# A change to a kernel

A Trainium2 kernel in raw Bass. Each change is traced through the code before it is run; then its result is given, and at the end why.

## The inputs

From the reference program:

~~~python
kernel_name = 'mk_seq_postln_d1_jaxref_r4_17ef04'
~~~

The reference program's inputs, by name, type and shape:

~~~text
L0_attn_x: float32 [32, 512, 256]
L0_attn_Wk: float32 [256, 256]
L0_attn_Wv: float32 [256, 256]
L0_attn_Wr: float32 [256, 256]
L0_attn_Wo: float32 [256, 256]
L0_attn_spatial_decay: float32 [256]
L0_attn_spatial_first: float32 [256]
L0_attn_mix_k: float32 [256]
L0_attn_mix_v: float32 [256]
L0_attn_mix_r: float32 [256]
L0_ffn_attention_mask: float32 [4, 1, 1024, 1024]
L0_ffn_position_ids: int32 [4, 1024]
L0_ffn_router_w: float32 [256, 1]
L0_ffn_router_b: float32 [1]
L0_ffn_wq: float32 [256, 256]
L0_ffn_wk: float32 [256, 256]
L0_ffn_wv: float32 [256, 256]
L0_ffn_wo: float32 [256, 256]
L0_ffn_w1: float32 [256, 1024]
L0_ffn_w2: float32 [1024, 256]
L0_ffn_ln1: float32 [256]
L0_ffn_ln2: float32 [256]
~~~

## The kernel

This version passes the check below. Parts that the changes do not touch are left out, as marked.

~~~python
import concourse.bass as bass
from concourse import mybir
from contextlib import ExitStack
import numpy as np
def rwkv_then_selected_block_kernel(nc, x_tok, x_chan, w_attn, columns, mask_rows, positions,
                                    router_w, router_b, w_qk, w_v, w_o, w_up, w_down,
                                    out):
    fp32 = mybir.dt.float32
    i32 = mybir.dt.int32
    u32 = mybir.dt.uint32
    ALU = mybir.AluOpType
    ACT = mybir.ActivationFunctionType
    AX = mybir.AxisListType
    P = 128
    B, T, C = x_tok.shape
    CC = C // P
    TJ = T // P
    HALF = C // 4
# ... lines 19 to 22 left out
    K = T // 8
    KC = K - 1
    NP = B // 2
    H, HD = 16, 16
    F = w_up.shape[1]
    FC = F // P
    GP = 2
    NG = NP // GP
# ... lines 31 to 35 left out
    MAGIC = 12582912.0
    NEG = -3.0e38
    ctx = ExitStack()
    with ctx:
        def sb(name, shape, dt=fp32):
            return ctx.enter_context(nc.sbuf_tensor(name, shape, dt))
        def sem(name):
            return ctx.enter_context(nc.semaphore(name))
        wa = sb("wa", [P, 4, CC, C])
# ... lines 45 to 52 stand in the diff
        gains = cols[:, 2 * CC:4 * CC].rearrange("p (a c) -> p a c", c=CC)
        mix = cols[:, 4 * CC:4 * CC + 3]
        euw = sb("euw", [P, 2, CC])
        ewb = sb("ewb", [P, CC, T])
# ... lines 57 to 64 stand in the diff
        stats_all = sb("stats_all", [P, B, TJ, 7])
# ... lines 66 to 72 stand in the diff
            n = 1
            for s in shape:
                n *= s
            a = arena[:, top[0]:top[0] + n]
            top[0] += n
            assert top[0] <= ARENA, top[0]
            if len(shape) == 2:
                a = a.rearrange("p (a b) -> p a b", b=shape[1])
            elif len(shape) == 3:
                a = a.rearrange("p (a b c) -> p a b c", b=shape[1], c=shape[2])
            return a
        def both(*shape):
            return [place(*shape), place(*shape)]
        xs = [place(T) for _ in range(4)]
        xc = [place(CC, T) for _ in range(4)]
        xm = both(3, T)
        xt = [place(TJ, C) for _ in range(RING)]
        ek = both(CC, T)
        er = both(CC, T)
        ekv = place(CC, T)
        ab = both(2 * CC, T)
        aa = [x[:, 0:CC, :] for x in ab]
        bb = [x[:, CC:2 * CC, :] for x in ab]
        ld = both(CC, T)
        gg = both(CC, T)
        junk = place(TJ, C)
        diff = place(T)
        st6 = both(TJ, 6)
# ... lines 101 to 106 stand in the diff
        topv = sb("topv", [B, K])
        topi = sb("topi", [B, K], u32)
        topf = sb("topf", [B, K])
        ones = sb("ones", [B, P])
        slots4 = sb("slots4", [B, 4, K])
        bcol = sb("bcol", [P, 3])
        bcol_i = sb("bcol_i", [P, 1], i32)
        sel = sb("sel", [P, 4, NP])
        row_i = sb("row_i", [P, NP], i32)
# ... lines 116 to 123 left out
        tcol = sb("tcol", [P, TJ])
# ... lines 125 to 127 left out
        fst = sb("fst", [P, 2, GP, 10])
        dtick = sb("dtick", [P, 1])
        top[0] = 0
        xsel = place(NP, C)
        x1 = place(NP, C)
        mall = place(NP, K)
        after_mall = top[0]
        ib = place(NP, 2 * K)
        oh = place(NP, TJ, P)
        mrow = [place(T) for _ in range(RING)]
        mrt = both(TJ, P)
        squares = both(C)
        spread = place(4, 512)
        assert top[0] <= ARENA - 4224
        top[0] = ARENA - 4224
        pr = both(H, K)
        vblk = [place(2, H // 2 * 34) for _ in range(RING)]
        top[0] = after_mall
# ... lines 146 to 153 stand in the diff
        rtmp = place(2 * C)
        qT = both(CC, P)
        kblk = [place(CC, 2 * P) for _ in range(2)]
        sc = place(H, K)
        mx = both(H)
        pT = both(H // 2, P)
# ... lines 160 to 169 stand in the diff
        row_out = [sem(f"row_out{p}") for p in range(4)]
        w_in = sem("w_in")
        w2_in = sem("w2_in")
        small_in = sem("small_in")
        edges_zero = sem("edges_zero")
        ident_made = sem("ident_made")
        consts_made = sem("consts_made")
        eu_made = sem("eu_made")
        ewb_made = sem("ewb_made")
# ... lines 179 to 228 left out
        sin_done = sem("sin_done")
        x_made = sem("x_made")
        ssq_done = sem("ssq_done")
# ... lines 232 to 236 left out
        mall_done = sem("mall_done")
# ... lines 238 to 251 left out
        mx_done = sem("mx_done")
        sub_done = sem("sub_done")
        exp_done = sem("exp_done")
        p_turned = sem("p_turned")
        pT_done = sem("pT_done")
        pv_ready = sem("pv_ready")
        rd_done = sem("rd_done")
        o_done = sem("o_done")
        o_turned = sem("o_turned")
# ... lines 261 to 266 stand in the diff
        hn2_made = sem("hn2_made")
        hn2_turned = sem("hn2_turned")
        h2T_done = sem("h2T_done")
        up_ready = sem("up_ready")
        gelu_done = sem("gelu_done")
        dn_ready = sem("dn_ready")
        x2_done = sem("x2_done")
        x2_read = sem("x2_read")
        x2_weighted = sem("x2_weighted")
        fbn_done = sem("fbn_done")
        fag_done = sem("fag_done")
        fvar_done = sem("fvar_done")
        fpow_done = sem("fpow_done")
# ... lines 280 to 286 stand in the diff
        out_v = out.rearrange("b (p j) c -> b p j c", j=TJ)
        out_rows = out.rearrange("b t c -> (b t) c")
        def rstd_of(tile, at):
            return tile[:, at.n:at.n + 1] if isinstance(at.n, int) else tile[:, bass.ts(at.n, 1)]
        def pair_at(g, i):
            return slice(GP * g.n + i, GP * g.n + i + 1) if isinstance(g.n, int) else bass.ds(g.n * GP + i, 1)
        def first_part_over(eng):
            for k in range(RING):
                eng.wait_ge(row_out[k], 16 * (B // RING))
        block = ctx.enter_context(nc.Block())
        DEPTH = 3
        def periods(eng, period):
            for k in range(RING):
                period(At(0, k))
            with eng.Fori(1, B // RING) as i:
                for k in range(RING):
                    period(At(i, k))
            for k in range(DEPTH):
                period(At(B // RING, k))
        class At:
            def __init__(self, i, k, ring=RING):
                self.i, self.k, self.ring = i + k // ring, k % ring, ring
                self.n = self.i * ring + self.k
                self.par, self.turn = self.k % 2, self.i * (ring // 2) + self.k // 2
            def back(self, d):
                return At(self.i, self.k - d, self.ring)
            def exists(self):
                return not isinstance(self.n, int) or 0 <= self.n < B
            def below(self, count):
                return not isinstance(self.n, int) or self.n < count
            def is_pair(self, back):
                return not isinstance(self.n, int) or 0 <= self.n - back < NP
            def had(self, d):
                return not isinstance(self.n, int) or self.n >= d
        def pairs(eng, period):
            for k in range(RING):
                period(At(0, k))
            with eng.Fori(1, NP // RING - 1) as i:
                for k in range(RING):
                    period(At(i, k))
            for k in range(RING + 4):
                period(At(NP // RING - 1, k))
        def by_twos(eng, count, step):
            for k in range(2):
                step(At(0, k, 2))
            with eng.Fori(1, count // 2 - 1) as i:
                for k in range(2):
                    step(At(i, k, 2))
            for k in range(2):
                step(At(count // 2 - 1, k, 2))
        def ahead(eng, period):
            for k in range(RING):
                period(At(0, k))
            with eng.Fori(1, NP // RING - 1) as i:
                for k in range(RING):
                    period(At(i, k))
            for k in range(RING):
                period(At(NP // RING - 1, k))
        def plain(eng, step):
            for k in range(RING):
                step(At(0, k))
            with eng.Fori(1, NP // RING) as i:
                for k in range(RING):
                    step(At(i, k))
        @block.sync
        def _(sp):
            sp.dma_start(cols[:, :], columns).then_inc(small_in, 16)
            sp.dma_start(rwb[:, :], router_w.rearrange("(a c) -> a c", a=1).to_broadcast([P, C])).then_inc(small_in, 16)
            sp.dma_start(ptok[:, :, :], positions.rearrange("(b t) a -> b (t a)", b=MB)[:, 0:T].rearrange("b (p j) -> p b j", j=TJ)).then_inc(pos_in, 16)
            sp.dma_start(rbb[:, :], router_b.rearrange("(a c) -> a c", a=1).to_broadcast([P, 1])).then_inc(small_in, 16)
            def load_channels(s):
                if s.had(RING):
                    sp.wait_ge(r_ready, s.n - (RING - 1))
                else:
                    sp.wait_ge(edges_zero, 2 * RING)
                sp.dma_start(xs[s.k][0:HALF, 1:T], x_chan[s.n, 0:HALF, 0:T - 1]).then_inc(chan_in[s.k], 16)
                sp.dma_start(xs[s.k][HALF:P, 0:T - 1], x_chan[s.n, HALF:P, 1:T]).then_inc(chan_in[s.k], 16)
                sp.dma_start(xc[s.k][:, :, :], chan_v[s.n]).then_inc(chan_in[s.k], 16)
            def load_tokens(s):
                if s.had(RING):
                    sp.wait_ge(row_out[s.k], 16 * s.i)
                sp.dma_start(xt[s.k][:, :, :], tok_v[s.n]).then_inc(tok_in[s.k], 16)
            def period(at):
                if at.back(-2).exists():
                    load_channels(at.back(-2))
                if at.exists():
                    load_tokens(at)
            load_channels(At(0, 0))
            sp.dma_start(wa[:, :, :, :], w_attn.rearrange("m (c p) o -> p m c o", p=P)).then_inc(w_in, 16)
# ... lines 376 to 388 stand in the diff
            g.memset(ident[:, :], 0.0).then_inc(ident_made, 1)
            pool.wait_ge(ident_made, 1)
# ... lines 391 to 397 stand in the diff
            g.iota(bcol_i[:, :], pattern=[[0, 1]], base=0, channel_multiplier=1).then_inc(b_iota, 1)
            for d in range(HD // 2):
                g.memset(inv[:, d:d + 1], float(1.0 / np.float32(10000.0) ** np.float32(2.0 * d / HD))).then_inc(inv_made, 1)
            g.memset(blk[:, :], 0.25).then_inc(blk_made, 1)
            pool.wait_ge(blk_made, 1)
            g.affine_select(out=blk[:, :], in_=blk[:, :], compare_op=ALU.is_ge, fill=0.0, base=0,
                            pattern=[[-HD, P // HD]], channel_multiplier=1).then_inc(blk_made, 1)
            pool.wait_ge(blk_made, 2)
            g.affine_select(out=blk[:, :], in_=blk[:, :], compare_op=ALU.is_ge, fill=0.0, base=HD - 1,
                            pattern=[[HD, P // HD]], channel_multiplier=-1).then_inc(blk_made, 1)
            pool.wait_ge(consts_made, 5)
            pool.wait_ge(small_in, 3 * 16)
# ... lines 410 to 416 stand in the diff
                    pool.wait_ge(r_ready, s.n - 1)
                g.tensor_tensor(diff[:, :], xc[s.k][:, 0, :], xs[s.k][:, :], ALU.subtract).then_inc(diff_made, 1)
                wait_apart(diff_made, s.n + 1)
                for m in range(3):
                    last = g.tensor_scalar(xm[s.par][:, m, :], diff[:, :], mix[:, m:m + 1], 0.0, ALU.mult, ALU.add)
                last.then_inc(scaled, 1)
            def mixes_of(s):
                pool.wait_ge(scaled, s.n + 1)
                for m in range(3):
                    last = g.tensor_tensor(xm[s.par][:, m, :], xm[s.par][:, m, :], xs[s.k][:, :], ALU.add)
                last.then_inc(mixed, 1)
            def log_sum_of(s):
                pool.wait_ge(ls_done, s.n + 1)
                g.tensor_tensor(ld[s.par][:, :, :], ld[s.par][:, :, :], er[s.par][:, :, :], ALU.add).then_inc(sum_done, 1)
            def scale_of(s):
# ... lines 432 to 434 left out
                g.tensor_tensor(stat[s.par][:, :, S1:S2 + 1], stat[s.par][:, :, VE:VN + 1], mhalf[:, 0:2 * TJ].rearrange("p (j a) -> p j a", a=2), ALU.pow).then_inc(s2_done, 1)
            differences_of(At(0, 0))
            mixes_of(At(0, 0))
# ... lines 438 to 447 left out
            for k in range(RING):
                period(At(0, k))
            with pool.Fori(1, B // RING - 1) as i:
                for k in range(RING):
                    period(At(i, k))
            for k in range(RING + DEPTH):
                period(At(B // RING - 1, k))
            def store_group(n):
                pool.wait_ge(outr_done, n + 1)
                for q in range(GP * n, GP * (n + 1)):
                    g.indirect_dma_start(out_rows, bass.IndirectOffsetOnAxis(ap=row_i[:, q:q + 1], axis=0),
                                         outr[:, q, :], None).then_inc(scattered, 16)
            pool.wait_ge(idx_ready, 2)
            first_part_over(pool)
            for q in range(NP):
                g.indirect_dma_start(xsel[:, q, :], None, out_rows,
                                     bass.IndirectOffsetOnAxis(ap=row_i[:, q:q + 1], axis=0)).then_inc(rows_in, 16)
            for q in range(NP):
                if q >= RING:
# ... lines 467 to 475 stand in the diff
                if g_ >= 1:
                    store_group(g_ - 1)
            store_group(NG - 1)
            pool.wait_ge(scattered, 16 * NP)
        @block.tensor
        def _(pe):
            mm = nc.tensor.matmul
            def projections(s):
                pe.wait_ge(mixed, s.n + 1)
                for m, ps, ready, used in ((0, psK, k_ready, ek_done), (1, psV, v_ready, ekv_done), (2, psR, r_ready, er_done)):
                    if s.had(1):
                        pe.wait_ge(used, s.n)
                    for o in range(CC):
                        for c in range(CC):
                            rhs = xm[s.par][:, m, :] if c == 0 else xc[s.k][:, c, :]
                            last = mm(ps[:, o, :], wa[:, m, c, o * P:(o + 1) * P], rhs, start=(c == 0), stop=(c == CC - 1))
                    last.then_inc(ready, 1)
            def outputs(s):
# ... lines 494 to 496 left out
                for j in range(TJ):
                    for c in range(CC):
                        last = mm(psY[:, j, :], gg[s.par][:, c, j * P:(j + 1) * P], wa[:, 3, c, :], start=(c == 0), stop=(c == CC - 1))
# ... lines 500 to 509 left out
            pe.wait_ge(consts_made, 5)
            pe.wait_ge(y_added, B)
            for j in range(TJ):
                last = nc.tensor.transpose(ps[0:B, 7, j * P:(j + 1) * P], weights[:, j * B:(j + 1) * B], ident[:, :])
            last.then_inc(w_turned, 1)
            def slots_turn(i):
                for h in range(2):
                    last = mm(ps[h * K:(h + 1) * K, 5 + i // 2, i * NP:(i + 1) * NP], slots4[:, i, :], ident[0:B, h:B:2], start=True, stop=True)
# ... lines 518 to 521 left out
            for i in range(4):
                pe.wait_ge(spread_made, i + 1)
                mm(ps[:, i, :], ones[:, :], spread[0:B, i, :], start=True, stop=True).then_inc(ib_ready, 1)
# ... lines 525 to 527 left out
            def pick_values(at):
# ... lines 529 to 531 left out
                for j in range(TJ):
                    last = mm(ps[:, 6 + at.par, 0:4], oh[:, at.n, j, :], tokval[:, 2 * at.n:2 * at.n + 2, j, :],
                              start=(j == 0), stop=(j == TJ - 1))
                last.then_inc(values_picked, 1)
            def mask_turn(at):
# ... lines 537 to 539 left out
                for j in range(TJ):
                    last = nc.tensor.transpose(ps[:, at.par, j * P:(j + 1) * P],
                                               mrow[at.k].rearrange("p (q j) -> p j q", j=TJ)[:, j, :], ident[:, :])
                last.then_inc(mt_turned, 1)
            def mask_pick(at):
                pe.wait_ge(mt_copied, at.n + 1)
                if at.had(2):
                    pe.wait_ge(mall_done, at.n - 1)
                for j in range(TJ):
                    last = mm(ps[:, 2 + at.par, 0:P], mrt[at.par][:, j, :], oh[:, at.n, j, :], start=(j == 0), stop=(j == TJ - 1))
                last.then_inc(mm_done, 1)
            for q in range(NP):
                pick_values(At(q // RING, q % RING))
            pe.wait_ge(ib_copied, 4)
            mask_turn(At(0, 0))
            def mask_period(at):
                if at.back(-1).below(NP):
# ... lines 557 to 559 left out
            def project_qk(at):
# ... lines 561 to 563 left out
                for c in range(CC):
                    last = mm(ps[:, 7, :], hnT[at.par][:, c, :], wqk[:, c, :], start=(c == 0), stop=(c == CC - 1))
                last.then_inc(qk_ready, 1)
            def project_v(at):
                if at.had(3):
                    pe.wait_ge(o_done, at.n - 2)
                for c in range(CC):
                    last = mm(ps[:, 4, 0:C], hnT[at.par][:, c, :], wv[:, c, :], start=(c == 0), stop=(c == CC - 1))
# ... lines 572 to 594 left out
            def scores(at):
# ... lines 596 to 599 left out
                for b in range(2):
                    for c in range(CC):
                        for t in range(4):
                            rows = slice(32 * t, 32 * t + 32)
                            keys = kblk[at.par][rows, c, :].rearrange("p (h k) -> p h k", h=2)
                            last = mm(ps[b * K:(b + 1) * K, t, c * P:(c + 1) * P].rearrange("p (h k) -> p h k", h=2),
# ... lines 606 to 613 left out
            def values(at, v_before):
                pe.wait_ge(pT_done, at.n + 1)
                pe.wait_ge(vblk_done, v_before)
                for b in range(2):
                    for hp in range(H // 2):
                        last = mm(ps[b * K:(b + 1) * K, 4, hp * 34:(hp + 1) * 34], pT[at.par][:, hp % 4 * CC + hp // 4, b * K:(b + 1) * K],
                                  vblk[at.k][:, b, hp * 34:(hp + 1) * 34], start=True, stop=True)
                last.then_inc(pv_ready, 1)
            def project_o(at):
                pe.wait_ge(oT_done, at.n + 1)
                for c in range(CC):
                    last = mm(ps[:, 6, 0:C], oT[at.par][:, c, :], wo[:, c, :], start=(c == 0), stop=(c == CC - 1))
# ... lines 626 to 632 left out
            def att_period(at):
                if at.below(NP):
# ... lines 635 to 637 left out
                if at.below(NP):
# ... lines 639 to 641 left out
                if at.back(-1).below(NP):
                    hn_turn(at.back(-1))
                if at.is_pair(1):
                    scores(at.back(1))
                if at.below(NP):
                    qk_turn(at, at.n + 2 if at.back(-1).below(NP) else NP)
                if at.is_pair(4):
                    hn2_turn(at.back(4), at.n + 1 if at.below(NP) else NP)
                if at.is_pair(2):
                    values(at.back(2), at.n + 1 if at.below(NP) else NP)
                if at.is_pair(4):
# ... lines 653 to 685 stand in the diff
        def _(act):
            a = nc.scalar
            a.preload_act_table_set("natural_log_exp_and_others")
            act.wait_ge(small_in, 3 * 16)
            a.activation(euw[:, :, :], uw, ACT.Exp, scale=1.0 / T).then_inc(eu_made, 1)
            act.wait_ge(consts_made, 5)
            def exp_k_of(s):
                act.wait_ge(k_ready, s.n + 1)
                if s.had(2):
# ... lines 695 to 712 left out
            def rows_of(s):
                act.wait_ge(nm_done, s.n + 1)
                for j in range(TJ):
# ... lines 716 to 737 left out
            a.activation(trg[:, :, :, :].rearrange("p a n d -> p (a n d)"), trn[:, :, :].rearrange("p a n -> p (a n)"), ACT.Sin).then_inc(sin_done, 1)
# ... lines 739 to 744 left out
            def square_of(at):
                act.wait_ge(x_made, at.n + 1)
                if at.had(2):
                    act.wait_ge(ssq_done, at.n - 1)
                a.activation(squares[at.par], xsel[:, at.n, :], ACT.Square, accum_out=rstd_of(ssq, at)).then_inc(ssq_done, 1)
# ... lines 750 to 753 left out
            act.wait_ge(ssq_done, NP)
            a.activation(rstd[:, :], ssq[:, :], ACT.Ln, scale=1.0 / C, bias=lnbias[:, 1:2]).then_inc(rstd_done, 1)
# ... lines 756 to 764 left out
            def v_copy(at):
# ... lines 766 to 768 left out
                for b in range(2):
                    for h in range(2):
                        dst = vblk[at.k][h * K:(h + 1) * K, b, :].rearrange("p (n d) -> p n d", d=34)[:, :, h * HD:(h + 1) * HD]
                        src = ps[b * K:(b + 1) * K, 4, 0:C].rearrange("p (n d) -> p n d", d=2 * HD)[:, :, h * HD:(h + 1) * HD]
                        last = a.activation(dst, src, ACT.Copy)
# ... lines 774 to 794 left out
            def oT_copy(at):
# ... lines 796 to 798 left out
                a.activation(oT[at.par].rearrange("p c k -> p (c k)"), ps[:, 6, 0:C], ACT.Copy).then_inc(oT_done, 1)
            def norm2_of(at):
# ... lines 801 to 803 left out
                a.activation(norm2[at.par][:, 1:2], norm2[at.par][:, 0:1], ACT.Ln, scale=1.0 / C, bias=lnbias[:, 1:2]).then_inc(ln2_done, 1)
                act.wait_ge(ln2_done, at.n + 1)
                a.activation(norm2[at.par][:, 2:3], norm2[at.par][:, 1:2], ACT.Exp, scale=-0.5).then_inc(rstd2_done, 1)
            def h2T_copy(at):
                act.wait_ge(hn2_turned, at.n + 1)
                for c in range(CC):
                    last = a.activation(h2T[:, c, bass.ts(at.n, P)], ps[:, 7, c * P:(c + 1) * P], ACT.Copy, scale=gains[:, 1, c:c + 1])
                last.then_inc(h2T_done, 1)
            def att_period(at):
# ... lines 813 to 816 left out
                if at.below(NP):
# ... lines 818 to 820 left out
                if at.back(-1).below(NP):
                    hnT_copy(at.back(-1))
                if at.below(NP):
                    q_copy(at)
                    k_copy(at)
                if at.is_pair(4):
                    h2T_copy(at.back(4))
                if at.is_pair(1):
                    exp_p(at.back(1))
            hnT_copy(At(0, 0))
            act.wait_ge(bm_made, 1)
            act.wait_ge(zeros_made, 3 * RING + 2)
            pairs(act, att_period)
# ... lines 834 to 840 stand in the diff
            by_twos(act, NG, gelu_of)
        @block.vector
        def _(dve):
            v = nc.vector
            for k in range(RING):
                v.memset(xs[k][0:HALF, 0:1], 0.0).then_inc(edges_zero, 1)
                v.memset(xs[k][HALF:P, T - 1:T], 0.0).then_inc(edges_zero, 1)
            v.memset(ewb[:, :, :], 1.0).then_inc(ewb_made, 1)
# ... lines 849 to 852 left out
            v.tensor_scalar(bcol[:, 1:2], bcol[:, 0:1], float(T), None, ALU.mult)
            v.tensor_scalar(bcol[:, 2:3], bcol[:, 0:1], float(MB - 1), 2048.0, ALU.min, ALU.mult)
            for j in range(TJ):
                v.tensor_scalar(tcol[:, j:j + 1], bcol[:, 0:1], float(TJ), float(j), ALU.mult, ALU.add)
            dve.wait_ge(pos_in, 16)
            v.tensor_copy(tokval[:, 0:MB, :, 1], ptok[:, :, :])
            v.tensor_copy(tokval[:, MB:B, :, 1], ptok[:, MB - 1, :].unsqueeze(1).to_broadcast([P, B - MB, TJ])).then_inc(b_made, 1)
# ... lines 860 to 863 left out
            for c in range(CC):
                v.tensor_scalar(ewb[:, c, :], ewb[:, c, :], euw[:, 1, c:c + 1], None, ALU.mult).then_inc(ewb_made, 1)
# ... lines 866 to 869 left out
            v.tensor_scalar(rwb[:, :], rwb[:, :], rwst[:, 6:7], None, ALU.subtract).then_inc(rw_chain, 1)
            dve.wait_ge(rw_chain, 3)
            dve.wait_ge(ewb_made, 1 + CC)
            def recurrence_of(s):
# ... lines 874 to 876 left out
                v.tensor_tensor(ekv[:, :, :], ek[par][:, :, :], psV[:, :, :], ALU.mult).then_inc(ekv_done, 1)
# ... lines 878 to 881 left out
                for c in range(CC):
                    v.tensor_tensor_scan(bb[par][:, c, 1:T], ewb[:, c, 0:T - 1], ek[par][:, c, 0:T - 1], 0.0, ALU.mult, ALU.add)
                dve.wait_ge(ekv_done, s.n + 1)
                for c in range(CC):
                    last = v.tensor_tensor_scan(aa[par][:, c, 1:T], ewb[:, c, 0:T - 1], ekv[:, c, 0:T - 1], 0.0, ALU.mult, ALU.add)
                last.then_inc(scan_done, 1)
                dve.wait_ge(scan_done, s.n + 1)
                for c in range(CC):
                    last = v.scalar_tensor_tensor(bb[par][:, c, :], ek[par][:, c, :], euw[:, 0, c:c + 1], bb[par][:, c, :], ALU.mult, ALU.add)
                last.then_inc(den_done, 1)
                for c in range(CC):
                    last = v.scalar_tensor_tensor(aa[par][:, c, :], ekv[:, c, :], euw[:, 0, c:c + 1], aa[par][:, c, :], ALU.mult, ALU.add)
# ... lines 894 to 897 left out
            def gate_of(s):
# ... lines 899 to 903 left out
                for c in range(CC):
                    last = v.tensor_tensor(gg[par][:, c, :].rearrange("p (j q) -> p q j", j=TJ),
                                           aa[par][:, c, :].rearrange("p (q j) -> p q j", j=TJ),
                                           ld[par][:, c, :].rearrange("p (q j) -> p q j", j=TJ), ALU.mult)
                last.then_inc(g_ready, 1)
            def statistics_of(s):
# ... lines 910 to 912 left out
                v.tensor_tensor(xt[s.k][:, :, :], psY[:, :, :], xt[s.k][:, :, :], ALU.add).then_inc(y_added, 1)
                dve.wait_ge(y_added, s.n + 1)
                for j in range(TJ):
                    last = v.bn_stats(st6[par][:, j, :], xt[s.k][:, j, :])
                last.then_inc(bn_done, 1)
                for j in range(TJ):
                    if j == TJ - 1:
                        dve.wait_ge(bn_done, s.n + 1)
                    v.tensor_tensor_reduce(junk[:, j, :], xt[s.k][:, j, :], rwb[:, :], 1.0, 0.0, ALU.mult, ALU.add,
                                           stat[par][:, j, 2:3])
                for j in range(TJ):
# ... lines 924 to 926 left out
                v.tensor_scalar(stat[par][:, :, VE], stat[par][:, :, VAR], EPS, None, ALU.add)
                v.tensor_scalar(stat[par][:, :, VN], stat[par][:, :, VAR], 1.0 + EPS / 4, EPS * EPS / 4, ALU.mult, ALU.add).then_inc(t2_done, 1)
            def shift_of(s):
                dve.wait_ge(s2_done, s.n + 1)
                v.scalar_tensor_tensor(nm[s.par][:, :], stat[s.par][:, :, MEAN], -1.0, stat[s.par][:, :, S2], ALU.mult, ALU.mult).then_inc(nm_done, 1)
# ... lines 932 to 950 left out
            link(v.tensor_tensor(weights[:, :].rearrange("p (j b) -> p b j", j=TJ), stats_all[:, :, :, DOT], stats_all[:, :, :, S1], ALU.mult))
            v.tensor_scalar(weights[:, :], weights[:, :], rbb[:, 0:1], None, ALU.add).then_inc(w_ready, 1)
            link(v.tensor_tensor(tokval[:, :, :, 0], stats_all[:, :, :, VN], stats_all[:, :, :, S2], ALU.mult))
            link(v.tensor_tensor(tokval[:, :, :, 0], tokval[:, :, :, 0], stats_all[:, :, :, S1], ALU.mult))
            dve.wait_ge(w_turned, 1)
            link(v.tensor_copy(wseq[0][:, :].rearrange("b (p j) -> b j p", j=TJ), ps[0:B, 7, :].rearrange("b (j p) -> b j p", j=TJ)))
            for r in range(K // 8):
                eight = slice(8 * r, 8 * r + 8)
# ... lines 959 to 963 left out
            v.tensor_scalar(slots4[:, 0, :], topf[:, :], bcol[0:B, 1:2], None, ALU.add)
            v.tensor_scalar(slots4[:, 1, :], topf[:, :], 2.0, bcol[0:B, 2:3], ALU.mult, ALU.add).then_inc(idx_listed, 1)
            for i in range(4):
                v.tensor_tensor(spread[0:B, i, :].rearrange("b (n k) -> b n k", k=K), topf[:, :].unsqueeze(1).to_broadcast([B, B // 4, K]),
                                ident[0:B, i * B // 4:(i + 1) * B // 4].unsqueeze(2).to_broadcast([B, B // 4, K]), ALU.mult).then_inc(spread_made, 1)
# ... lines 969 to 971 left out
            link(v.tensor_scalar(slots4[:, 3, :], topv[:, :], topv[:, K - 1:K], -1.0, ALU.is_gt, ALU.mult))
            v.tensor_scalar(slots4[:, 3, :], slots4[:, 3, :], 2.0, None, ALU.add)
# ... lines 974 to 985 left out
            v.tensor_copy(sel[:, 2:4, :].rearrange("p a n -> p (a n)"), ps[:, 6, 2 * NP:4 * NP]).then_inc(sel_made, 1)
            dve.wait_ge(sel_made, 1)
            def one_hot(at):
                v.tensor_tensor(oh[:, at.n, :, :], ib[:, at.n, :].unsqueeze(1).to_broadcast([P, TJ, P]),
                                tcol[:, :].unsqueeze(2).to_broadcast([P, TJ, P]), ALU.is_equal).then_inc(oh_made, 1)
            def keep_values(at):
                dve.wait_ge(values_picked, at.n + 1)
                for b in range(2):
                    block = slice(b * K, (b + 1) * K)
                    last = v.tensor_copy(slotval[block, at.n, :], ps[block, 6 + at.par, 2 * b:2 * b + 2])
                last.then_inc(values_kept, 1)
            def x_of(at):
                dve.wait_ge(rows_in, 16 * NP)
                dve.wait_ge(values_kept, at.n + 1)
                v.tensor_scalar(xsel[:, at.n, :], xsel[:, at.n, :], slotval[:, at.n, 0:1], None, ALU.mult).then_inc(x_made, 1)
            def pick_period(at):
                if at.back(-2).below(NP):
                    one_hot(at.back(-2))
                keep_values(at)
            for i in range(4):
                dve.wait_ge(ib_copied, i + 1)
                if i == 0:
                    one_hot(At(0, 0))
                    one_hot(At(0, 1))
# ... lines 1010 to 1012 left out
            HF = HD // 2
            link(v.tensor_tensor(ang[:, :].rearrange("p (n d) -> p n d", d=HF), slotval[:, :, 1].unsqueeze(2).to_broadcast([P, NP, HF]),
                                 inv[:, :].unsqueeze(1).to_broadcast([P, NP, HF]), ALU.mult))
            v.tensor_scalar(trn[:, 0, :], ang[:, :], TWO_PI_INV, 0.25, ALU.mult, ALU.add)
            link(v.tensor_scalar(trn[:, 1, :], ang[:, :], TWO_PI_INV, None, ALU.mult))
            link(v.tensor_scalar(trn[:, :, :], trn[:, :, :], MAGIC, MAGIC, ALU.add, ALU.subtract))
            trf = trg[:, :, :, :].rearrange("p a n d -> p a (n d)")
            twice = ang[:, :].unsqueeze(1).to_broadcast([P, 2, NP * HF])
            link(v.scalar_tensor_tensor(trf, trn[:, :, :], -C1, twice, ALU.mult, ALU.add))
            link(v.scalar_tensor_tensor(trf, trn[:, :, :], -C2, trf, ALU.mult, ALU.add))
            link(v.scalar_tensor_tensor(trf, trn[:, :, :], -C3, trf, ALU.mult, ALU.add))
            link(v.tensor_scalar(trf[:, 0, :], trf[:, 0, :], HALF_PI, None, ALU.add))
            v.tensor_scalar(trn[:, :, :], trf, PI, -PI, ALU.min, ALU.max).then_inc(ang_ready, 1)
            def mask_keep(at):
                dve.wait_ge(mm_done, at.n + 1)
                for b in range(2):
                    block = slice(b * K, (b + 1) * K)
                    last = v.tensor_copy(mall[block, at.n, :], ps[block, 2 + at.par, block])
                last.then_inc(mall_done, 1)
# ... lines 1032 to 1036 left out
            mask_keep(At(NP // RING, -1))
            dve.wait_ge(rstd_done, 2)
            dve.wait_ge(mall_done, NP)
            dve.wait_ge(sin_done, 1)
            def normed(at):
                if at.had(2):
                    dve.wait_ge(hn_turned, at.n - 1)
                v.tensor_scalar(hn[at.par], xsel[:, at.n, :], rstd_of(rstd, at), None, ALU.mult).then_inc(hn_made, 1)
            def normed2(at):
                dve.wait_ge(rstd2_done, at.n + 1)
                v.tensor_scalar(hn2[at.par], x1[:, at.n, :], norm2[at.par][:, 2:3], None, ALU.mult).then_inc(hn2_made, 1)
            def softmax_in(at):
# ... lines 1049 to 1051 left out
                mask = mall[:, at.n, :].unsqueeze(1).unsqueeze(1).to_broadcast([P, 4, 4, K])
                v.tensor_tensor(sc.rearrange("p (t h) k -> p t h k", t=4), ps[:, 0:4, 0:256].rearrange("p t (h k) -> p t h k", k=K),
                                mask, ALU.add).then_inc(s_done, 1)
# ... lines 1055 to 1057 left out
                v.tensor_tensor(sc[:, :, 0:KC], sc[:, :, 0:KC], mx[at.par].unsqueeze(2).to_broadcast([P, H, KC]),
                                ALU.subtract).then_inc(sub_done, 1)
            def rope(at):
# ... lines 1061 to 1063 left out
                src = ps[:, 7, :].rearrange("p (h a d) -> p h a d", a=2, d=HF)
                dst = rq[at.par].rearrange("p (h a d) -> p h a d", a=2, d=HF)
                tmp = rtmp.rearrange("p (h a d) -> p h a d", a=2, d=HF)
                cos = trg[:, 0, at.n, :].unsqueeze(1)
                sin = trg[:, 1, at.n, :].unsqueeze(1)
                v.tensor_tensor(dst, src, cos.unsqueeze(1).to_broadcast([P, 2 * H, 2, HF]), ALU.mult)
                for half in range(2):
                    last = v.tensor_tensor(tmp[:, :, half, :], src[:, :, 1 - half, :], sin.to_broadcast([P, 2 * H, HF]), ALU.mult)
                last.then_inc(rope_part, 1)
                dve.wait_ge(rope_part, at.n + 1)
                for half, op in ((0, ALU.subtract), (1, ALU.add)):
                    last = v.tensor_tensor(dst[:, :, half, :], dst[:, :, half, :], tmp[:, :, half, :], op)
                last.then_inc(rope_done, 1)
            def output_of(at):
# ... lines 1078 to 1083 left out
                v.tensor_tensor(osb[at.par].rearrange("p (n h d) -> p n h d", h=2, d=HD), o[:, :, 0:32].rearrange("p n (h d) -> p n h d", h=2),
                                rd[at.par].rearrange("p (n h) -> p n h", h=2).unsqueeze(3).to_broadcast([P, H // 2, 2, HD]),
                                ALU.mult).then_inc(o_done, 1)
            def residual(at):
                dve.wait_ge(wo_ready, at.n + 1)
                v.tensor_tensor(x1[:, at.n, :], ps[:, 6, 0:C], xsel[:, at.n, :], ALU.add).then_inc(x1_done, 1)
            def att_period(at):
                if at.below(NP):
                    rope(at)
                if at.back(-2).below(NP):
                    normed(at.back(-2))
                if at.is_pair(4):
                    normed2(at.back(4))
                if at.is_pair(1):
                    softmax_in(at.back(1))
                if at.is_pair(2):
                    output_of(at.back(2))
                if at.is_pair(3):
                    residual(at.back(3))
# ... lines 1103 to 1118 stand in the diff
                last.then_inc(fbn_done, 1)
                dve.wait_ge(fbn_done, g.n + 1)
                v.memset(dtick[:, :], 0.0)
                for i in range(GP):
                    last = v.bn_aggr(f[:, i, 6:8], f[:, i, 0:6])
                last.then_inc(fag_done, 1)
                dve.wait_ge(fag_done, g.n + 1)
                v.tensor_scalar(f[:, :, 8], f[:, :, 7], EPS, None, ALU.add).then_inc(fvar_done, 1)
                dve.wait_ge(fpow_done, g.n + 1)
                for i in range(GP):
# ... lines 1129 to 1135 stand in the diff
    from concourse import mybir as mb
    from concourse.bass_utils import run_bass_kernel_spmd as run
    nc = bacc.Bacc("TRN2", target_bir_lowering=False, num_devices=1)
    x = np.asarray(inputs["L0_attn_x"])
    arrays = {
        "x_tok": x,
        "x_chan": x.transpose(0, 2, 1),
        "w_attn": np.stack([np.asarray(inputs["L0_attn_" + n]).T for n in ("Wk", "Wv", "Wr", "Wo")]),
        "columns": np.concatenate(
# ... lines 1145 to 1150 left out
        "w_qk": np.concatenate([inputs["L0_ffn_wq"], inputs["L0_ffn_wk"]], axis=1),
        "w_v": inputs["L0_ffn_wv"],
        "w_o": inputs["L0_ffn_wo"],
        "w_up": inputs["L0_ffn_w1"],
        "w_down": inputs["L0_ffn_w2"],
# ... lines 1156 to 1161 left out
~~~

## The check

Each version is built for the chip and then run in the instruction-level simulator with its race detector on. The run must end, and the outputs must be finite and agree with the reference within bounds. A version can fail by a data race, a semaphore race, a deadlock, NaN or inf, wrong values, a read of memory that it has not written, or a refusal by the build. The simulator fills memory that was never written with NaN and refuses most reads of bytes that still belong to an earlier tile.

## Change 1, to the kernel above

~~~diff
--- before.py
+++ after.py
@@ -45,8 +45,6 @@
         wqk = sb("wqk", [P, CC, 2 * C])
         wv = sb("wv", [P, CC, C])
         wo = sb("wo", [P, CC, C])
-        wup = sb("wup", [P, CC, F])
-        wdn = sb("wdn", [P, FC, C])
         ident = sb("ident", [P, P])
         cols = sb("cols", [P, 4 * CC + 3])
         uw = cols[:, 0:2 * CC].rearrange("p (a c) -> p a c", c=CC)
@@ -57,8 +55,8 @@
         rwb = sb("rwb", [P, C])
         rwst = sb("rwst", [P, 8])
         rbb = sb("rbb", [P, 1])
-        mhalf = sb("mhalf", [P, 2 * P])
-        phalf = sb("phalf", [P, P])
+        mhalf = sb("mhalf", [P, 2 * TJ])
+        zero_col = sb("zero_col", [P, 1])
         tick = sb("tick", [P, 1])
         lnbias = sb("lnbias", [P, 2])
         MEAN, VAR, DOT, VE, VN, S1, S2 = range(7)
@@ -66,7 +64,7 @@
         weights = sb("weights", [P, TJ * B])
         tokval = sb("tokval", [P, B, TJ, 2])
         ptok = sb("ptok", [P, MB, TJ], i32)
-        ARENA = 34000
+        ARENA = 29400
         arena = sb("arena", [P, ARENA])
         top = [0]
         def place(*shape):
@@ -101,6 +99,16 @@
         stat = both(TJ, 7)
         nm = both(TJ)
         ps = ctx.enter_context(nc.psum_tensor("ps", [P, 8, 512], fp32))
+        half_top = [0]
+        halves = sb("halves", [P, 14336], mybir.dt.float32r)
+        def place_half(a, b):
+            piece = halves[:, half_top[0]:half_top[0] + a * b].rearrange("p (a b) -> p a b", b=b)
+            half_top[0] += a * b
+            return piece
+        wup_hi, wup_lo = place_half(CC, F), place_half(CC, F)
+        wdn_hi, wdn_lo = place_half(FC, C), place_half(FC, C)
+        h2_hi, h2_lo = ([place_half(CC, GP * P), place_half(CC, GP * P)] for _ in range(2))
+        u_hi, u_lo = place_half(FC, GP * P), place_half(FC, GP * P)
         psK, psR, psV = ps[:, 0:2, :], ps[:, 2:4, :], ps[:, 4:6, :]
         psY = ps[:, 6:8, :].rearrange("p a (j c) -> p (a j) c", c=C)
         wseq = [sb("wseq0", [B, T]), sb("wseq1", [B, T])]
@@ -146,8 +154,7 @@
         h2T = place(CC, NP * P)
         hn2 = both(C)
         squares2 = both(C)
-        xshare = place(NP, C)
-        after_shares = top[0]
+        after_kept = top[0]
         hn = both(C)
         hnT = both(CC, P)
         rq = both(2 * C)
@@ -160,10 +167,12 @@
         rd = both(H)
         osb = both(C)
         oT = both(CC, P)
-        assert top[0] <= ARENA - 4224
-        top[0] = after_shares
+        w_stage = place(2048)
+        assert top[0] <= ARENA - 4224, top[0]
+        top[0] = after_kept
         uT = both(FC, GP * P)
         x2 = both(GP, C)
+        share = both(GP, C)
         outr = place(NP, C)
         chan_in = [sem(f"chan_in{p}") for p in range(4)]
         tok_in = [sem(f"tok_in{p}") for p in range(4)]
@@ -261,6 +270,13 @@
         oT_done = sem("oT_done")
         wo_ready = sem("wo_ready")
         x1_done = sem("x1_done")
+        w_staged = sem("w_staged")
+        w_split = sem("w_split")
+        w_rounded = sem("w_rounded")
+        h2_rounded = sem("h2_rounded")
+        h2_split = sem("h2_split")
+        u_rounded = sem("u_rounded")
+        u_split = sem("u_split")
         ssq2_done = sem("ssq2_done")
         ln2_done = sem("ln2_done")
         rstd2_done = sem("rstd2_done")
@@ -280,7 +296,6 @@
         outr_done = sem("outr_done")
         scattered = sem("scattered")
         rows_in = sem("rows_in")
-        shares_made = sem("shares_made")
         mrow_in = [sem(f"mrow_in{k}") for k in range(4)]
         chan_v = x_chan.rearrange("b (c p) t -> b p c t", p=P)
         tok_v = x_tok.rearrange("b (p j) c -> b p j c", j=TJ)
@@ -376,13 +391,18 @@
             load_channels(At(0, 1))
             for k in range(RING):
                 period(At(0, k))
-            for dst, src in ((wqk, w_qk), (wv, w_v), (wo, w_o), (wup, w_up), (wdn, w_down)):
+            for dst, src in ((wqk, w_qk), (wv, w_v), (wo, w_o)):
                 sp.dma_start(dst[:, :, :], src.rearrange("(c p) o -> p c o", p=P)).then_inc(w2_in, 16)
             with sp.Fori(1, B // RING - 1) as i:
                 for k in range(RING):
                     period(At(i, k))
             for k in range(RING):
                 period(At(B // RING - 1, k))
+            sp.wait_ge(mall_done, NP)
+            sp.wait_ge(ssq_done, NP)
+            sp.dma_start(w_stage.rearrange("p (c o) -> p c o", o=F), w_up.rearrange("(c p) o -> p c o", p=P)).then_inc(w_staged, 16)
+            sp.wait_ge(w_split, 1)
+            sp.dma_start(w_stage.rearrange("p (c o) -> p c o", o=C), w_down.rearrange("(c p) o -> p c o", p=P)).then_inc(w_staged, 16)
         @block.gpsimd
         def _(pool):
             g = nc.gpsimd
@@ -391,7 +411,7 @@
             g.affine_select(out=ident[:, :], in_=ident[:, :], compare_op=ALU.not_equal, fill=1.0,
                             base=0, pattern=[[-1, P]], channel_multiplier=1).then_inc(ident_made, 1)
             g.memset(mhalf[:, :], -0.5).then_inc(consts_made, 1)
-            g.memset(phalf[:, :], 0.5).then_inc(consts_made, 1)
+            g.memset(zero_col[:, :], 0.0).then_inc(consts_made, 1)
             g.memset(ones[:, :], 1.0).then_inc(consts_made, 1)
             g.memset(lnbias[:, 0:1], -DEN_EXP * LN2).then_inc(consts_made, 1)
             g.memset(lnbias[:, 1:2], 1e-6).then_inc(consts_made, 1)
@@ -410,7 +430,7 @@
             def wait_apart(semaphore, value):
                 pool.wait_ge(semaphore, value)
                 if not isinstance(value, int):
-                    g.tensor_tensor(tick[:, :], mhalf[:, 0:1], phalf[:, 0:1], ALU.add)
+                    g.tensor_tensor(tick[:, :], mhalf[:, 0:1], zero_col[:, :], ALU.add)
             def differences_of(s):
                 pool.wait_ge(chan_in[s.k], 48 * (s.i + 1))
                 if s.had(2):
@@ -467,9 +487,11 @@
                     pool.wait_ge(mt_turned, q - RING + 1)
                 g.indirect_dma_start(mrow[q % RING], None, mask_rows,
                                      bass.IndirectOffsetOnAxis(ap=msk_i[:, q:q + 1], axis=0)).then_inc(mrow_in[q % RING], 16)
-            pool.wait_ge(x_made, NP)
-            pool.wait_ge(mall_done, NP)
-            g.tensor_tensor(xshare, xsel, sel[:, 3, :].unsqueeze(2).to_broadcast([P, NP, C]), ALU.mult).then_inc(shares_made, 1)
+            for n, (hi, lo) in enumerate(((wup_hi, wup_lo), (wdn_hi, wdn_lo))):
+                pool.wait_ge(w_staged, 16 * (n + 1))
+                g.tensor_copy(hi.rearrange("p c o -> p (c o)"), w_stage).then_inc(w_rounded, 1)
+                pool.wait_ge(w_rounded, n + 1)
+                g.tensor_tensor(lo.rearrange("p c o -> p (c o)"), w_stage, hi.rearrange("p c o -> p (c o)").bitcast(fp32), ALU.subtract).then_inc(w_split, 1)
             for g_ in range(NG):
                 pool.wait_ge(fvar_done, g_ + 1)
                 g.tensor_tensor(fst[:, g_ % 2, :, 9], fst[:, g_ % 2, :, 8], mhalf[:, 0:GP], ALU.pow).then_inc(fpow_done, 1)
@@ -653,33 +675,36 @@
                     pe.wait_ge(h2T_done, at.back(4).n + 1)
                 if at.is_pair(3):
                     project_o(at.back(3))
-            pe.wait_ge(w2_in, 5 * 16)
+            pe.wait_ge(w2_in, 3 * 16)
             hn_turn(At(0, 0))
             pairs(pe, att_period)
             def up(g):
-                pe.wait_ge(h2T_done, GP * (g.n + 1))
+                pe.wait_ge(h2_split, g.n + 1)
                 for k in range(FC // 2):
                     if g.had(1):
                         pe.wait_ge(gelu_done, FC // 2 * (g.n - 1) + k + 1)
                     for h in range(2):
-                        f = 2 * k + h
+                        chunk = slice((2 * k + h) * P, (2 * k + h + 1) * P)
                         for c in range(CC):
-                            last = mm(ps[:, k, h * GP * P:(h + 1) * GP * P], wup[:, c, f * P:(f + 1) * P],
-                                      h2T[:, c, bass.ts(g.n, GP * P)], start=(c == 0), stop=(c == CC - 1))
+                            for t, (w, x) in enumerate(((wup_hi, h2_hi), (wup_hi, h2_lo), (wup_lo, h2_hi))):
+                                last = mm(ps[:, k, h * GP * P:(h + 1) * GP * P], w[:, c, chunk], x[g.par][:, c, :],
+                                          start=(c == 0 and t == 0), stop=(c == CC - 1 and t == 2))
                     last.then_inc(up_ready, 1)
             def down(g):
-                pe.wait_ge(gelu_done, FC // 2 * (g.n + 1))
+                pe.wait_ge(u_split, g.n + 1)
                 if g.had(2):
                     pe.wait_ge(x2_read, g.n - 1)
                 for i in range(GP):
                     for f in range(FC):
-                        last = mm(ps[:, 4 + g.par, i * C:(i + 1) * C], uT[g.par][:, f, i * P:(i + 1) * P], wdn[:, f, :],
-                                  start=(f == 0), stop=(f == FC - 1))
+                        for t, (x, w) in enumerate(((u_hi, wdn_hi), (u_hi, wdn_lo), (u_lo, wdn_hi))):
+                            last = mm(ps[:, 4 + g.par, i * C:(i + 1) * C], x[:, f, i * P:(i + 1) * P], w[:, f, :],
+                                      start=(f == 0 and t == 0), stop=(f == FC - 1 and t == 2))
                 last.then_inc(dn_ready, 1)
             def mlp_period(g):
                 if g.back(-1).below(NG):
                     up(g.back(-1))
                 down(g)
+            pe.wait_ge(w_split, 2)
             up(At(0, 0, 2))
             by_twos(pe, NG, mlp_period)
         @block.scalar
@@ -834,7 +859,7 @@
             a.preload_act_table(ACT.Gelu_apprx_tanh)
             def gelu_of(g):
                 if g.had(2):
-                    act.wait_ge(dn_ready, g.n - 1)
+                    act.wait_ge(u_split, g.n - 1)
                 for k in range(FC // 2):
                     act.wait_ge(up_ready, FC // 2 * g.n + k + 1)
                     a.activation(uT[g.par][:, 2 * k:2 * k + 2, :].rearrange("p f n -> p (f n)"), ps[:, k, :], ACT.Gelu_apprx_tanh).then_inc(gelu_done, 1)
@@ -1103,16 +1128,37 @@
             normed(At(0, 0))
             normed(At(0, 1))
             pairs(dve, att_period)
-            dve.wait_ge(shares_made, 1)
             dve.wait_ge(x1_done, NP)
+            def split_h2(g):
+                dve.wait_ge(h2T_done, GP * (g.n + 1))
+                if g.had(2):
+                    dve.wait_ge(up_ready, FC // 2 * (g.n - 1))
+                full = h2T[:, :, bass.ts(g.n, GP * P)]
+                v.tensor_copy(h2_hi[g.par], full).then_inc(h2_rounded, 1)
+                dve.wait_ge(h2_rounded, g.n + 1)
+                v.tensor_tensor(h2_lo[g.par], full, h2_hi[g.par].bitcast(fp32), ALU.subtract).then_inc(h2_split, 1)
+            def split_u(g):
+                dve.wait_ge(gelu_done, FC // 2 * (g.n + 1))
+                if g.had(1):
+                    dve.wait_ge(dn_ready, g.n)
+                v.tensor_copy(u_hi, uT[g.par]).then_inc(u_rounded, 1)
+                dve.wait_ge(u_rounded, g.n + 1)
+                v.tensor_tensor(u_lo, uT[g.par], u_hi.bitcast(fp32), ALU.subtract).then_inc(u_split, 1)
+            def mlp_period(g):
+                if g.back(-2).below(NG):
+                    split_h2(g.back(-2))
+                if g.back(-1).below(NG):
+                    split_u(g.back(-1))
+                finish(g)
             def finish(g):
                 x2g, f, pair0 = x2[g.par], fst[:, g.par, :, :], bass.ts(g.n, GP)
+                v.tensor_tensor(share[g.par], xsel[:, pair0, :], sel[:, 3, pair0].unsqueeze(2).to_broadcast([P, GP, C]), ALU.mult)
                 dve.wait_ge(dn_ready, g.n + 1)
                 v.tensor_tensor(x2g, ps[:, 4 + g.par, :].rearrange("p (i c) -> p i c", c=C), x1[:, pair0, :], ALU.add).then_inc(x2_read, 1)
                 dve.wait_ge(x2_read, g.n + 1)
                 v.tensor_tensor(x2g, x2g, sel[:, 2, pair0].unsqueeze(2).to_broadcast([P, GP, C]), ALU.mult).then_inc(x2_weighted, 1)
                 dve.wait_ge(x2_weighted, g.n + 1)
-                v.tensor_tensor(x2g, x2g, xshare[:, pair0, :], ALU.add).then_inc(x2_done, 1)
+                v.tensor_tensor(x2g, x2g, share[g.par], ALU.add).then_inc(x2_done, 1)
                 dve.wait_ge(x2_done, g.n + 1)
                 for i in range(GP):
                     last = v.bn_stats(f[:, i, 0:6], x2g[:, i, :])
@@ -1129,7 +1175,10 @@
                     last = v.tensor_scalar(outr[:, pair_at(g, i), :].rearrange("p a c -> p (a c)"), x2g[:, i, :],
                                            f[:, i, 6:7], f[:, i, 9:10], ALU.subtract, ALU.mult)
                 last.then_inc(outr_done, 1)
-            by_twos(dve, NG, finish)
+            split_h2(At(0, 0, 2))
+            split_h2(At(0, 1, 2))
+            split_u(At(0, 0, 2))
+            by_twos(dve, NG, mlp_period)
 def kernel(**inputs):
     import numpy as np
     import concourse.bacc as bacc
~~~

### Trace

1. Hunks in order.
 - wup, wdn removed.
 - mhalf shrinks to [P, 2*TJ]; phalf becomes zero_col [P, 1].
 - ARENA goes from 34000 to 29400.
 - New float32r tensor `halves` (14336 words) holds the hi/lo pieces.
 - xshare leaves the arena. w_stage joins the attention layout, share joins the MLP layout.
 - Seven semaphores added, shares_made removed.
 - SP stages w_up and w_down late; w2_in carries three loads.
 - Pool constants and tick change; Pool's share product is replaced by weight splitting.
 - PE up/down use three products per chunk and new waits.
 - ACT gelu waits on u_split.
 - DVE gains split_h2 and split_u, and computes share itself.

2. Sizes: `H, HD = 16, 16` gives C=256, CC=2. psY over two banks gives TJ=4, T=512, K=64. spread of 512 equals B/4*K, so B=32, NP=16, NG=8. up fills banks 0..3 ahead of `4 + g.par`, so FC=8, F=1024. halves: 4*2048 for the weights, 4*512 for h2, 2*2048 for u, exactly 14336. The pieces fit.

3. Does SBUF still fit? Printed tensors in words: weights 4096; ident, cols, euw 143; ewb 1024; rwb to lnbias 277; stats_all, weights, tokval 1280; arena 29400; halves 14336; wseq 1024; top lists, ones, slots4 576; bcol, sel, row_i, tcol, fst, dtick 129. The sum is 52285 words, 209140 bytes. The SBUF page of the Trainium skill gives about 208 KiB usable, leaving about 920 words. Still to fit are ptok (under 128 words) and tensors declared in omitted lines: ang 128, trn 256, trg 256, ssq, rstd and slotval about 64, and small ones near 40. That makes roughly 870 if all stand outside the arena. The margin is thin and the omitted declarations prevent an exact total; no overflow is shown.

4. Arena asserts. Phase one: xs 2048, xc 4096, xm 3072, xt 4096, ek, er 4096, ekv 1024, ab 4096, ld, gg 4096, junk 1024, diff 512, st6, stat, nm 112: ends at 28272, under 29400. Selection phase: after_mall 9216; ib to 11264, oh to 19456, mrow to 21504, mrt to 22528, squares to 23040, spread to 25088. The limit is 29400-4224 = 25176, so it passes. Attention: after_kept 14336, kblk 17408..18432, sc to 19456, mx to 19488, pT to 21536, rd, osb, oT to 22592, w_stage to 24640. MLP: uT to 18432, x2 to 19456, share to 20480, outr to 24576. All asserts hold.

5. pr and vblk now lie at 25176..29400, over gg, junk, diff, st6, stat and nm. Formerly they began at 29776, clear of phase one. Are vblk's constant fills issued before phase one ends? The lines incrementing zeros_made are left out. The printed lines show no early write. This stays an open risk.

6. kblk formerly covered 21504..22528, exactly mrt; now it covers oh for pairs 12 and 13. mrt is read by mask_pick 14 and 15, later than picks 12 and 13, so a wait that protected mrt would protect these bytes too.

7. w_stage covers 22592..24640: squares and spread. SP waits `mall_done, NP` and `ssq_done, NP`. The second covers ACT's writes into squares. spread was read by PE before ib_ready; PE waits `ib_copied, 4` before any mask turn, and mall_done 16 descends from that. The first DMA is ordered.
 - Second DMA: `w_split, 1` comes after both Pool reads of w_stage, since the subtract waits for w_rounded 1.
 - w_staged is 16, then 32, with only one DMA in flight at a time, so no partial increments mix.

8. Pool split: tensor_copy writes hi, the wait on w_rounded precedes reading hi through bitcast, lo follows. All operands are SBUF, so Pool is allowed. hi is stored as float32r and read as 4-byte fp32; the flattened views have 2048 elements on both sides. The Trainium skill does not bar a float32r output here. `pe.wait_ge(w_split, 2)` precedes the first up.

9. The removed Pool waits, x_made NP and mall_done NP, guarded xsel and xshare. Pool's compute no longer touches either; first_part_over still precedes its gathers and scatters. DVE wrote xsel itself and later waits rstd_done 2, which descends from ACT's reads after x_made. sel is behind `sel_made, 1`.

10. Constants: mhalf, zero_col, ones and two lnbias columns still make consts_made 5. Visible mhalf uses need columns 0:8, 0:1 and 0:2; width 8 suffices.

11. DVE/PE trips. Group 0: split_h2(0), split_h2(1); up(0) needs h2_split 1; gelu(0) reaches 4; split_u(0) gives u_split 1.
 - DVE period 0: split_h2(2) waits up_ready 4, met by up(0). split_u(1) waits gelu_done 8 and dn_ready 1. PE period 0 runs up(1) with h2_split 2, then down(0) with u_split 1; both are available.
 - Middle, g=4: split_h2(6) waits up_ready 20, the end of up(4), issued in PE period 3. split_u(5) waits gelu_done 24 and dn_ready 5; gelu(5) needs u_split 4, up(5) needs h2_split 6, both earlier.
 - Last: g=6 skips split_h2(8), does split_u(7); g=7 only finishes. down(7) needs u_split 8 and x2_read 6.
 No cycle appears.

12. Buffer reuse: h2 pieces by parity wait for up(g-2). The single u pair waits `dn_ready, g.n`, when down(g-1) has read it. uT reuse in gelu(g) waits u_split g-1, after both DVE reads of group g-2. back(-1) and back(-2) carry ring 2, so par is right when k wraps.

13. Could share be read before it is written? It is issued ahead of the x2 add on the same queue. VectorE is strict FIFO, and waits on x2_read and x2_weighted from later DVE instructions stand between. The VectorE page warns about reads directly behind a write; here there are intervening operations and waits. Reuse two groups later follows x2_done.

14. MLP overlaps: share lies over mx and pT. Residual's `wo_ready, 16` comes from PE after values(15) read pT. uT writes follow up_ready, after DVE's h2_split at the end of attention. outr pairs 8..15 lie over w_stage; those writes follow dn_ready, which follows PE's w_split 2 wait.

15. Matmul groups: start only at c=0,t=0 and stop at the last; bank halves are filled one after the other, so a cleared bit hurts no open group. Outputs of 256 fp32 stay in one bank. hi*hi + hi*lo + lo*hi omits only lo*lo, so precision should hold.

16. Weighing: no printed line shows a failure. The riskiest new access is w_stage over squares and spread, closed by SP's `sp.wait_ge(mall_done, NP)` and `sp.wait_ge(ssq_done, NP)`. Residual risks are SBUF space (H) and the unseen vblk fills (B). The forecast is a pass.

Verdict before the run: it passes the check (chance of passing: 75 in 100).

### Result

The version passed the check.

## Why change 1 passed

A near version failed with a data race:

~~~text
RaceCondition: Single-core race (core 0)
WRITE(arena) without proper synchronization with prior op WRITE(arena) which is Activation instruction #358, but this WRITE is only synchronized with Activation instructions through #357. The current op is SDMA packets on HWDGE queue of SP (qSPDynamicHW) engines 0,1,2,3,4,5,6,7,8,9,10,11,12,13,14,15 (#136 on engine 0).
Prior Instruction I-3216 : ACT Activation out=[dt.float32@arena_set+22784:[[29400, 128], [1, 256]], dt.float32@ssq_set:R[Activation_tmp_3214][[16, 128], [1, 1]]] in=[dt.float32@arena_set:R[Activation_tmp_3210][[29400, 128], [1, 256]], 0, 1, 0] func=ActivationFunctionType.Square  update:S[ssq_done]++1
[cut]
~~~

From that version to this one:

~~~diff
--- before.py
+++ after.py
@@ -400,5 +400,5 @@
                 period(At(B // RING - 1, k))
             sp.wait_ge(mall_done, NP)
-            sp.wait_ge(sin_done, 1)
+            sp.wait_ge(ssq_done, NP)
             sp.dma_start(w_stage.rearrange("p (c o) -> p c o", o=F), w_up.rearrange("(c p) o -> p c o", p=P)).then_inc(w_staged, 16)
             sp.wait_ge(w_split, 1)
~~~

The riskiest place is the first staging DMA. Recounted, `w_stage` occupies arena words 22592 to 24640. The two `squares` buffers occupy 22528 to 23040, and `spread` starts at 23040. ACT's Square writes `squares[at.par]` and signals `ssq_done`, so SP's `sp.wait_ge(ssq_done, NP)` holds the DMA until all 16 squares have landed. `sp.wait_ge(mall_done, NP)` follows the PE reads of `spread`, because PE waits `ib_copied, 4` before its first mask turn.

The near version had `sp.wait_ge(sin_done, 1)` there instead. ACT issues that Sin before the squares, so its count says nothing of them. The message names the pair. The prior write is a Square at `arena_set+22784`, which is the second `squares` buffer, 192 words into `w_stage`, with `update:S[ssq_done]++1`. The later write is a DMA on SP's queue, ordered only through Activation #357 while the Square is #358. This is likely the last, odd-numbered pair.

The deciding rule comes from the message and the code: a DMA onto reused bytes must be synchronized with the last accesses to them; here, for the Squares, the wait on the increment attached to them does that. The PSUM page gives the same reason: an engine-attached update fires on completion.

On a chip. No chip run of this version is shown, and a pass in the simulator leaves that open.

The trace in hindsight. The forecast was right. Step 7 decided it: it placed `w_stage` at 22592..24640 over `squares` and `spread` and named `ssq_done, NP` as the cover for ACT's writes, the very line missing in the near version. Steps 3 and 5 left doubts on omitted declarations and the `vblk` fills; the passing run settles these for the checker. Step 14's claim that `wo_ready` 16 follows the `pT` reads partly rests on left-out lines. Step 15's precision claim, with `lo` itself stored as float32r, was not proved by a page; the result shows it within the check's bounds.

To carry over. When a change places a DMA target over arena bytes that an earlier phase used, list every engine that last wrote or read those words and check that the issuing queue waits on the increment of that last access or on a signal that descends from it, as `mall_done` does for `spread`, not on an earlier signal from the same engine.
